# A change to a kernel

A Trainium2 kernel in raw Bass. Each change is traced through the code before it is run; then its result is given, and at the end why.

## The inputs

From the reference program:

~~~python
kernel_name = 'mk_decoder_preln_d2_seqx_r4_e06c68'
~~~

The reference program's inputs, by name, type and shape:

~~~text
x: float32 [16, 128, 256]
ctx_1024: float32 [16, 128, 256]
L0_attn_w_q: float32 [256, 1024]
L0_attn_w_k: float32 [256, 1024]
L0_attn_w_v: float32 [256, 1024]
L0_attn_w_u: float32 [1024, 256]
L0_attn_b_u: float32 [256]
L0_xattn_in_proj_w: float32 [768, 256]
L0_xattn_in_proj_b: float32 [768]
L0_xattn_out_proj_w: float32 [256, 256]
L0_xattn_out_proj_b: float32 [256]
L0_ffn_gamma: float32 [256]
L0_ffn_beta: float32 [256]
L0_ffn_w_q: float32 [2048, 256]
L0_ffn_keys: float32 [8, 64, 2, 128]
L0_ffn_key_in: float32 [4096, 256]
L0_ffn_key_out: float32 [4096, 256]
L1_attn_Wq: float32 [256, 256]
L1_attn_bq: float32 [256]
L1_attn_Wk: float32 [256, 256]
L1_attn_bk: float32 [256]
L1_attn_Wv: float32 [256, 256]
L1_attn_bv: float32 [256]
L1_attn_Wo: float32 [256, 256]
L1_attn_bo: float32 [256]
L1_attn_g: float32 [16]
L1_attn_Wg1: float32 [128, 256]
L1_attn_bg1: float32 [128]
L1_attn_Wg2: float32 [16, 128]
L1_attn_bg2: float32 [16]
L1_xattn_W: float32 [256, 256]
L1_xattn_b: float32 [256]
L1_ffn_gate_w: float32 [16, 256]
L1_ffn_expert_bias: float32 [16]
L1_ffn_w_gate: float32 [16, 256, 256]
L1_ffn_w_up: float32 [16, 256, 256]
L1_ffn_w_down: float32 [16, 256, 256]
L1_ffn_shared_gate_w: float32 [256, 256]
L1_ffn_shared_up_w: float32 [256, 256]
L1_ffn_shared_down_w: float32 [256, 256]
~~~

## The kernel

This version passes the check below. Parts that the changes do not touch are left out, as marked.

~~~python
from contextlib import ExitStack
import concourse.bass as bass
from concourse import mybir
P = 128
D = 256
KD = D // P
NB = 16
PAIRS = NB // 2
NH = 16
UNITS = 8
LN_EPS = 1e-5
NEG = -1.0e30
# ... lines 13 to 22 left out
        self.sem, self.per = sem, per
    def at(self, i, k):
        return self.per * i + k + 1
class Chain:
    def __init__(self, sem, per=None, ahead=0):
        self.sem, self.per, self.ahead, self.i, self.k = sem, per, ahead, 0, 0
# ... lines 29 to 44 left out
        sem = self.ctx.enter_context(self.nc.semaphore(f"{self.tag}_{name}"))
# ... lines 46 to 51 left out
        for sem in self.sems:
# ... lines 53 to 105 left out
    def transposed(self, pe, bank, ident, n, one=None):
# ... lines 107 to 112 left out
class HeadAttention:
    def __init__(self, s, head_dim, ident, mask, attnT, gated=False, vector_copies=()):
# ... lines 115 to 117 left out
        self.rows = 64 if head_dim == 64 else 32
# ... lines 119 to 170 left out
        before = self.probT_ready[u % 2]
# ... lines 172 to 179 left out
    def pe_weighted(self, pe, i, u, par, v_ap):
# ... lines 181 to 185 left out
        for j in range(4):
            h = 4 * g + j
            shared = self.rows == 32
            row = 64 * (h % 2) if not shared else 32 * ((h % self.tile_heads) // 2)
            col = (h // self.tile_heads) % (2 * self.chunk_units if not shared else 2)
            last = pe.matmul(self.out_bank[row:row + self.rows, col * P:(col + 1) * P], v_ap(par, b, h),
# ... lines 192 to 201 left out
    def on_pe(self, pe, i, par, scores, v_ap, before, after):
        for u in range(UNITS):
# ... lines 204 to 211 left out
            after(u)
# ... lines 213 to 234 left out
    def on_act(self, act, i, before, after):
        for u in range(UNITS):
# ... lines 237 to 243 left out
            after(u)
# ... lines 245 to 248 left out
    def on_dve(self, dve, i, par, before, after, gate=None):
        self.links.begin(i)
        for u in range(UNITS):
# ... lines 252 to 264 left out
            after(u)
# ... lines 266 to 268 left out
def stage_causal_attention(nc, x, ident, ones_row, ident_bf, mask_bf, half_mask, x_in, w_q, w_k, w_v, w_u, b_u):
# ... lines 270 to 275 left out
    with ExitStack() as ctx:
        s = Scope(nc, ctx, "a0")
        w_nat = s.sb("w_nat", [P, 3, KD, HW])
        w = [s.sb(f"w_{part}", [P, 3, KD, HW], F32R) for part in ("high", "low")]
        wu = s.sb("wu", [P, MT, D])
        bu = s.sb("bu", [P, D])
        xnT = [s.sb(f"xnT_{part}", [P, KD, 2 * P], F32R) for part in ("high", "low")]
# ... lines 283 to 318 left out
        def _(pe):
            def produce(n, r):
# ... lines 321 to 325 left out
                elif r < 10:
                    which = 0 if r < 6 else 1
                    for m in range(2):
                        t = 2 * ((r - 2) % 4) + m
                        for k in range(KD):
                            last = split_product(pe, bank[:, m * 256:(m + 1) * 256],
                                                 [part[:, which, k, t * P:(t + 1) * P] for part in w],
                                                 [part[:, k, :] for part in xnT], k == 0, k == KD - 1)
                else:
                    b, half = (r - 10) // 2, (r - 10) % 2
                    for k in range(KD):
                        last = split_product(pe, bank[:, :], [part[:, k, b * P:(b + 1) * P] for part in xnT],
                                             [part[:, 2, k, half * 512:(half + 1) * 512] for part in w],
# ... lines 339 to 362 left out
            for i, par in pairs_by_two(pe):
# ... lines 364 to 370 left out
                def after(u):
                    if u == 0 and exists(i + 1):
                        ring.wait_slot(pe, i + 1, 0)
                        ring.wait_slot(pe, i + 1, 1)
                    for r in AFTER.get(u, ()):
                        produce(i + 1, r)
                att.on_pe(pe, i, par, scores, head_values, before, after)
# ... lines 378 to 432 left out
        def _(dve):
# ... lines 434 to 454 left out
            for i, par in pairs_by_two(dve):
# ... lines 456 to 458 left out
                def after(u):
                    if u == 3:
                        ln.statistics(dve, i + 2)
                    if u == 5:
                        ln.apply(dve, i + 2)
                    if u == 7:
                        before(UNITS)
                att.on_dve(dve, i, par, before, after)
# ... lines 467 to 480 left out
        self.bank = [s.ps(f"ring{n}", [P, 512]) for n in range(2)]
# ... lines 482 to 507 left out
class Turner:
# ... lines 509 to 518 left out
    def on_pe(self, pe):
        for n, (blocks, _) in enumerate(self.jobs):
            pe.wait_ge(self.copied[n % 2], n // 2)
            at = 0
            for b in blocks:
                rows = b.shape[0]
                last = pe.transpose(self.banks[n % 2][:, at:at + rows], b, self.ident[0:rows, 0:rows])
                at += rows
# ... lines 527 to 555 left out
def token_major(pe, dst, rows, w):
    for k in range(KD):
        last = pe.matmul(dst, rows(k), w(k), start=(k == 0), stop=(k == KD - 1))
    return last
def stage_chunked_attention(nc, x, ident, ones_row, ident_bf, mask_bf, head_mask, ctx_in, w_in, b_in, w_out, b_out):
    HD = D // NH
    NQ, NK, NV, NO = 0, D, 2 * D, 3 * D
    SLOTS = 5
    AFTER = {0: (2, 3), 7: (4,), 8: (0, 1)}
    with ExitStack() as ctx:
# ... lines 566 to 623 left out
        def _(pe):
# ... lines 625 to 664 left out
            for i, par in pairs_by_two(pe):
# ... lines 666 to 673 left out
                def after(u):
                    if u == 0 and exists(i + 1):
                        ring.wait_slot(pe, i + 1, 0)
                        ring.wait_slot(pe, i + 1, 1)
                    for r in AFTER.get(u, ()):
                        produce(i + (1 if r >= 2 else 2), r)
                att.on_pe(pe, i, par, scores, head_values, before, after)
                after(UNITS)
# ... lines 682 to 710 left out
        def _(dve):
# ... lines 712 to 735 left out
            for i, par in pairs_by_two(dve):
# ... lines 737 to 740 left out
                def after(u):
                    if u == 1:
                        ln.statistics(dve, i + 2)
                    if u == 2:
                        ln.apply(dve, i + 2)
                    if u == 7:
                        before(UNITS)
                att.on_dve(dve, i, par, before, after)
# ... lines 749 to 754 left out
        self.bank = [s.ps(f"ring{n}", [P, 512]) for n in range(2)]
# ... lines 756 to 758 left out
        bank, count = self.slot[name][0], 0
# ... lines 760 to 772 left out
        bank = self.slot[name][0]
# ... lines 774 to 778 left out
        bank = self.slot[name][0]
# ... lines 780 to 784 left out
        bank = self.slot[name][0]
        eng.wait_ge(self.emptied[bank].sem, self._count(i, ahead, name) + 1)
def stage_gated_attention(nc, x, ident, head_mask, w_q, b_q, w_k, b_k, w_v, b_v, w_o, b_o, g_in, w_g1, b_g1, w_g2, b_g2):
# ... lines 788 to 792 left out
    with ExitStack() as ctx:
# ... lines 794 to 848 left out
        residual = [s.counting(f"residual{n}", 1) for n in range(2)]
# ... lines 850 to 901 left out
        def _(pe):
# ... lines 903 to 936 left out
            def scores(n, b, first=False):
                for half in range(2):
# ... lines 939 to 941 left out
                    for t in range(KD):
                        for m in range(2):
                            rows = slice(64 * half + 32 * m, 64 * half + 32 * m + 32)
                            last = pe.matmul(score[half][:, m, t * 2 * P:(t + 1) * 2 * P], kT[rows, b, t, :],
                                             qM[rows, b, t, :, :].rearrange("p a q -> p (a q)"), start=True, stop=True,
                                             skip_group_check=True)
                    last.then_inc(scored.sem, 1)
            def weigh(i, b, par):
                pe.wait_ge(exp_ready.sem, exp_ready.at(i, 2 * b + 2))
                pe.wait_ge(residual[b].sem, residual[b].at(i, 0))
# ... lines 952 to 1051 left out
        def _(dve):
# ... lines 1053 to 1098 left out
            def add_residual(i, b):
# ... lines 1100 to 1102 left out
                dve.tensor_tensor(tile, out[b][:, 0:D], tile, ALU.add).then_inc(residual[b].sem, 1)
# ... lines 1104 to 1333 left out
def stage_product_keys(nc, x, ident, gamma, beta, w_q, keys, key_in, key_out):
    H, NK, TOP = 8, 64, 8
    KW = P
    R = NK // 2
# ... lines 1338 to 1340 left out
    HALF = P // 2
    W_SCALE = 4096.0
    GT = 16
    GU = HALF // GT
    with ExitStack() as ctx:
        s = Scope(nc, ctx, "f")
        hT = s.sb("hT", [P, KD, TOKENS])
        kiT = [s.sb(f"kiT_{part}", [P, KD, SPLIT, P], F32R) for part in ("high", "low")]
        kiT_rest = s.sb("kiT_rest", [P, KD, R - SPLIT, P])
        ko = s.sb("ko", [P, R, D])
        gel = s.sb("gel", [P, R, 2 * P])
# ... lines 1352 to 1354 left out
        with ExitStack() as prep_ctx:
# ... lines 1356 to 1368 left out
            for k in range(KD):
                for r in range(0, R, 4):
                    blocks = [gel[:, r + j, k * P:(k + 1) * P] for j in range(4)]
                    if r < SPLIT:
                        turner.jobs.append((blocks, [part[:, k, r:r + 4, :].rearrange("p r c -> p (r c)") for part in kiT]))
# ... lines 1374 to 1391 left out
            def _(sp):
# ... lines 1393 to 1397 left out
                for b in range(2):
                    sp.dma_start(gel[b * NK:(b + 1) * NK, :, :],
                                 key_in.rearrange("(i r b) d -> b i r d", r=R, b=2)[b]).then_inc(in_loaded, 16)
                for b in range(2):
                    sp.dma_start(ko[b * NK:(b + 1) * NK, :, :],
                                 key_out.rearrange("(i r b) d -> b i r d", r=R, b=2)[b]).then_inc(kept, 16)
# ... lines 1404 to 1478 left out
        hT_pair = [s.sb(f"hT_pair_{part}", [P, KD, 2 * P], F32R) for part in ("high", "low")]
# ... lines 1480 to 1495 left out
        code_twice = s.sb("code_twice", [P, 2, HALF, 2], F16)
        w_twice = s.sb("w_twice", [P, 2, HALF, 2], F16)
        row_hot = s.sb("row_hot", [P, HALF, P], F16)
        col_hot = s.sb("col_hot", [P, 2, HALF, R], F16)
        sim_bank = [s.ps(f"sim{n}", [P, 512]) for n in range(2)]
        act_bank = [s.ps(f"act{n}", [P, 512]) for n in range(2)]
        g_bank = [s.ps(f"g{n}", [P, 512]) for n in range(2)]
        out_bank = s.ps("out", [P, 2, D])
        turn_bank = s.ps("turn", [P, 512])
        iota_made = s.sem("iota_made")
        iota_ready = s.sem("iota_ready")
        xb_ready = s.sem("xb_ready")
        sims_ready = s.sem("sims_ready")
        sims_used = s.counting("sims_used", 1)
        weight_in = s.sem("weight_in")
        weight_exp = s.sem("weight_exp")
        codes_ready = s.sem("codes_ready")
        codes_turned = s.counting("codes_turned", 1)
        codes_copied = s.counting("codes_copied", 1)
        hot_ready = s.sem("hot_ready")
        col_ready = s.counting("col_ready", 1)
        g_ready = [s.counting(f"g_ready{q}", GU) for q in range(2)]
        h_high = s.sem("h_high")
        h_low = s.sem("h_low")
        g_used = [s.counting(f"g_used{q}", GU) for q in range(2)]
        act_ready = [s.sem(f"act_ready{q}") for q in range(2)]
        act_used = [s.counting(f"act_used{q}", R // 4) for q in range(2)]
        out_ready = s.counting("out_ready", 2)
        out_used = [s.counting(f"out_used{t}", 1) for t in range(2)]
        PICK_LINKS, HOT_LINKS = 11, 3
        first_links = Chain(s.sem("first_links"))
        links = Chain(s.sem("links"), 2 * (PICK_LINKS + HOT_LINKS))
        block = s.block()
        @block.gpsimd
        def _(pool):
            pool.iota(ints[:, :], pattern=[[1, P]], base=0, channel_multiplier=0).then_inc(iota_made, 1)
        def weight_bank(m, q):
            return (g_bank if m % 2 == 0 else act_bank)[q]
        def batch_norm(act, n):
            if not exists(n):
                return
            for k in range(KD):
                last = act.activation(xbT[:, k, :], hT[:, k, bass.ds(n * 2 * P, 2 * P)], ACT.Identity,
                                      bias=bn_shift[:, k:k + 1], scale=bn_scale[:, k:k + 1])
            last.then_inc(xb_ready, 1)
            act.copy(hT_pair[0][:, :, :], hT[:, :, bass.ds(n * 2 * P, 2 * P)]).then_inc(h_high, 1)
        @block.tensor
        def _(pe):
            def similarities(i, t, step):
                if not exists(i):
                    return
                n = 2 * i + t
                ax, k = step // 2, step % 2
                if step == 0:
                    pe.wait_ge(xb_ready, i + 1)
                    pe.wait_ge(sims_used.sem, sims_used.at(n, 0))
                last = pe.matmul(sim_bank[ax][:, :], xbT[:, k, t * P:(t + 1) * P],
                                 fused[:, k, ax * 512:(ax + 1) * 512], start=(k == 0), stop=(k == KD - 1))
                if step == 3:
                    last.then_inc(sims_ready, 1)
            def turn_codes(i, t):
                if not exists(i):
                    return
                n = 2 * i + t
                pe.wait_ge(codes_ready, n + 1)
                pe.wait_ge(codes_copied.sem, codes_copied.at(n, 0))
                for m in range(3):
                    last = pe.transpose(turn_bank[:, m * P:(m + 1) * P],
                                        codes[:, m, :, :].rearrange("p a n -> p (a n)"), ident[:, :])
                last.then_inc(codes_turned.sem, 1)
            for step in range(4):
                similarities(0, 0, step)
            pe.wait_ge(kept, 32)
            for i in pairs_but_last(pe):
                def activations(u):
                    q = u % 2
                    pe.wait_ge(act_used[q].sem, act_used[q].at(i, u // 2))
                    for j in range(2):
                        for k in range(KD):
                            dst, r = act_bank[q][:, j * 2 * P:(j + 1) * 2 * P], 2 * u + j
                            if r < SPLIT:
                                last = split_product(pe, dst, [part[:, k, r, :] for part in kiT],
                                                     [part[:, k, :] for part in hT_pair], k == 0, k == KD - 1)
                            else:
# ... lines 1580 to 1615 stand in the diff
                    if u == 1:
# ... lines 1617 to 1627 stand in the diff
                if not exists(i):
                    return
                n = 2 * i + t
                act.wait_ge(weight_in, n + 1)
                act.activation(weight[:, :, :], weight[:, :, :], ACT.Exp).then_inc(weight_exp, 1)
            batch_norm(act, 0)
            exponentials(0, 0)
            for i in pairs_but_last(act):
                act.wait_ge(out_ready.sem, out_ready.at(i, 0))
                for u in range(16):
                    q = u % 2
                    act.wait_ge(act_ready[q], 8 * i + u // 2 + 1)
                    act.activation(gel[:, 2 * u:2 * u + 2, :].rearrange("p r t -> p (r t)"), act_bank[q][:, :],
                                   ACT.Gelu).then_inc(act_used[q].sem, 1)
                    if u == 13:
                        exponentials(i, 1)
                act.wait_ge(sims_ready, 2 * i + 2)
                batch_norm(act, i + 1)
                exponentials(i + 1, 0)
        @block.vector
        def _(dve):
            def choose(chain, i, t):
                if not exists(i):
                    return
                n = 2 * i + t
                dve.wait_ge(sims_ready, n + 1)
                dve.memset(spare[:, :], 0.0)
                for ax in range(2):
                    for h in range(H):
                        last = dve.max(best[:, ax, h, :], sim_bank[ax][:, h * NK:(h + 1) * NK])
                chain.link(dve, last)
                dve.memset(spare[:, :], 0.0)
                for ax in range(2):
                    for h in range(H):
                        last = dve.max_index(best_key[:, ax, h, :], best[:, ax, h, :],
                                             sim_bank[ax][:, h * NK:(h + 1) * NK])
                last.then_inc(sims_used.sem, 1)
                chain.link(dve, dve.tensor_tensor(
                    sums[:, :, :, :], best[:, 0, :, :].unsqueeze(3).broadcast_to([P, H, TOP, TOP]),
                    best[:, 1, :, :].unsqueeze(2).broadcast_to([P, H, TOP, TOP]), ALU.add))
                dve.memset(spare[:, :], 0.0)
                for h in range(H):
                    last = dve.max(pick[:, h, :], sums[:, h, :, :].rearrange("p a b -> p (a b)"))
                chain.link(dve, last)
                dve.tensor_tensor(weight[:, :, :], pick[:, :, :], pick[:, :, 0:1].broadcast_to([P, H, TOP]),
                                  ALU.subtract).then_inc(weight_in, 1)
                for h in range(H):
                    last = dve.max_index(pick_at[:, h, :], pick[:, h, :], sums[:, h, :, :].rearrange("p a b -> p (a b)"))
                chain.link(dve, last)
                dve.tensor_single_scalar(rank[:, 0, :], pick_at[:, :, :].rearrange("p h k -> p (h k)"), 3,
                                         ALU.logical_shift_right)
                chain.link(dve, dve.tensor_single_scalar(rank[:, 1, :], pick_at[:, :, :].rearrange("p h k -> p (h k)"), 7,
                                                         ALU.bitwise_and))
                chain.link(dve, dve.tensor_tensor(
                    match[:, :, :, :].rearrange("p a n k -> p (a n) k"),
                    rank[:, :, :].rearrange("p a n -> p (a n)").unsqueeze(2).broadcast_to([P, 2 * PICKS, TOP]),
                    iota[:, 0:TOP].unsqueeze(1).broadcast_to([P, 2 * PICKS, TOP]), ALU.is_equal))
                mv4 = match[:, :, :, :].rearrange("p a (h n) k -> p (a h) n k", h=H)
                chain.link(dve, dve.tensor_tensor(
                    mv4, mv4, best_key[:, :, :, :].rearrange("p a h k -> p (a h) k").unsqueeze(2)
                    .broadcast_to([P, 2 * H, TOP, TOP]), ALU.mult))
                with nc.allow_low_precision(reason="one key below 64 and seven zeros: exact"):
                    chain.link(dve, dve.tensor_reduce(index[:, :, :].rearrange("p a n -> p (a n)"),
                                                      match[:, :, :, :].rearrange("p a n k -> p (a n) k"), AX.X, ALU.add))
                dve.tensor_scalar(high[:, 0, :], index[:, 1, :], 1, 6, ALU.bitwise_and, ALU.logical_shift_left)
                chain.link(dve, dve.tensor_single_scalar(high[:, 1, :], index[:, 1, :], 1, ALU.logical_shift_right))
                dve.wait_ge(codes_turned.sem, codes_turned.at(n, 0))
                for d in range(2):
                    dve.tensor_tensor(codes[:, 0, d, :], high[:, 0, :], index[:, 0, :], ALU.add)
                    dve.tensor_copy(codes[:, 1, d, :], high[:, 1, :])
                dve.wait_ge(weight_exp, n + 1)
                chain.link(dve, dve.tensor_reduce(weight_sum[:, :], weight[:, :, :], AX.X, ALU.add))
                chain.link(dve, dve.reciprocal(weight_sum[:, :], weight_sum[:, :]))
                for d in range(2):
                    last = dve.scalar_tensor_tensor(
                        codes[:, 2, d, :].rearrange("p (h k) -> p h k", h=H), weight[:, :, :], W_SCALE,
                        weight_sum[:, :].unsqueeze(2).broadcast_to([P, H, TOP]), ALU.mult, ALU.mult)
                last.then_inc(codes_ready, 1)
            def one_hot(chain, i, t):
                if not exists(i):
                    return
                n = 2 * i + t
                dve.wait_ge(codes_turned.sem, codes_turned.at(n, 1))
                dve.wait_ge(g_ready[1].sem, g_ready[1].at(n, 0))
                turned = turn_bank[:, 0:3 * P].rearrange("p (m a t) -> p m a t", m=3, a=2)
                halves = [slice(q * HALF, (q + 1) * HALF) for q in range(2)]
                for q, rows in enumerate(halves):
                    dve.tensor_copy(code_twice[rows, :, :, :],
                                    turned[rows, 0:2, q, :].unsqueeze(3).broadcast_to([HALF, 2, HALF, 2]))
                    last = dve.tensor_copy(w_twice[rows, 0, :, :],
                                           turned[rows, 2, q, :].unsqueeze(2).broadcast_to([HALF, HALF, 2]))
                chain.link(dve, last)
                for q, rows in enumerate(halves):
                    last = dve.tensor_tensor(w_twice[rows, 1, :, :],
                                             turned[rows, 2, q, :].unsqueeze(2).broadcast_to([HALF, HALF, 2]),
                                             w_twice[rows, 0, :, :], ALU.subtract)
                last.then_inc(codes_copied.sem, 1)
                def by_twos(hot):
                    return hot.rearrange("p t (c d) -> p t c d", d=2)
                def per_token(twice, width):
                    return twice.unsqueeze(2).broadcast_to([P, HALF, width // 2, 2])
                def numbers(width):
                    return iota_half[:, 0:width].rearrange("p (c d) -> p c d", d=2).unsqueeze(1) \
                        .broadcast_to([P, HALF, width // 2, 2])
                chain.link(dve, dve.tensor_tensor(by_twos(col_hot[:, 1, :, :]), per_token(code_twice[:, 1, :, :], R), numbers(R),
                                                  ALU.is_equal))
                dve.wait_ge(codes_copied.sem, codes_copied.at(n, 1))
                chain.link(dve, dve.tensor_tensor(by_twos(col_hot[:, 0, :, :]), by_twos(col_hot[:, 1, :, :]),
                                                  per_token(w_twice[:, 0, :, :], R), ALU.mult))
                last = dve.tensor_tensor(by_twos(col_hot[:, 1, :, :]), by_twos(col_hot[:, 1, :, :]),
                                         per_token(w_twice[:, 1, :, :], R), ALU.mult)
                last.then_inc(col_ready.sem, 1)
                dve.tensor_tensor(by_twos(row_hot[:, :, :]), per_token(code_twice[:, 0, :, :], P), numbers(P),
                                  ALU.is_equal).then_inc(hot_ready, 1)
            def apply_weights(i, t):
                n = 2 * i + t
                for q in range(2):
                    dve.wait_ge(act_used[q].sem, act_used[q].at(i, R // 4))
                for m in range(GU):
                    for q in range(2):
                        t0 = t * P + q * HALF + GT * m
                        g = gel[:, :, t0:t0 + GT]
                        dve.wait_ge(g_ready[q].sem, g_ready[q].at(n, m + 1))
                        dve.scalar_tensor_tensor(g, weight_bank(m, q)[:, :].rearrange("p (t r) -> p r t", r=R), 1.0 / W_SCALE, g,
                                                 ALU.mult, ALU.mult).then_inc(g_used[q].sem, 1)
            def residual(i, t):
                dve.wait_ge(out_ready.sem, out_ready.at(i, t + 1))
                xb = x[:, bass.ds(2 * i + t, 1), :].rearrange("p a d -> p (a d)")
                dve.tensor_tensor(xb, out_bank[:, t, :], xb, ALU.add).then_inc(out_used[t].sem, 1)
            dve.wait_ge(iota_made, 1)
            dve.tensor_copy(iota_half[:, :], ints[:, :]).then_inc(iota_ready, 1)
            dve.tensor_copy(iota[:, :], ints[:, :]).then_inc(iota_ready, 1)
            dve.wait_ge(iota_ready, 2)
            def split_pair(i):
                if exists(i):
                    dve.wait_ge(h_high, i + 1)
                    dve.tensor_tensor(hT_pair[1][:, :, :], hT[:, :, bass.ds(i * 2 * P, 2 * P)], hT_pair[0][:, :, :],
                                      ALU.subtract).then_inc(h_low, 1)
            split_pair(0)
            choose(first_links, 0, 0)
            for i in pairs_but_last(dve):
                links.begin(i)
                one_hot(links, i, 0)
                choose(links, i, 1)
# ... lines 1772 to 1779 stand in the diff
                    links.end()
def stage_experts(nc, x, ident, ones_row, gate_w, gate_b, w_gate, w_up, w_down, s_gate, s_up, s_down):
    NE = 16
    TOP = 8
    ROUTE_SCALE = 2.826
    HID = 256
    TOKENS = NB * P
    GROUP = 512
    GROUPS = TOKENS // GROUP
    TAKEN = -3.0e38
    with ExitStack() as ctx:
        s = Scope(nc, ctx, "m")
        gw = s.sb("gw", [NE, D])
        gwT = s.sb("gwT", [P, KD, NE])
        gb_row = s.sb("gb_row", [1, NE])
        gate_bias = s.sb("gate_bias", [P, NE])
        xnT_pair = [s.sb(f"xnT_pair{n}", [P, KD, 2 * P]) for n in range(2)]
        xnT = [s.sb(f"xnT_{part}", [P, KD, TOKENS], F32R) for part in ("high", "low")]
        score = s.sb("score", [P, NB, NE])
        chosen_by = s.sb("chosen_by", [P, NB, NE])
        top = s.sb("top", [P, NB, TOP])
        left = s.sb("left", [P, NB, NE])
        total = s.sb("total", [P, NB])
        combine = s.sb("combine", [P, NB, NE + 1])
        w_nat = s.sb("w_nat", [P, 6, D])
        wT = [[s.sb(f"wT{n}_{part}", [P, 3, KD, HID], F32R) for part in ("high", "low")] for n in range(2)]
        silu = s.sb("silu", [P, 2, GROUP])
        act_up = s.sb("act_up", [P, 2, GROUP])
        hidden = [s.sb(f"hidden_{part}", [P, 2, 2, GROUP], F32R) for part in ("high", "low")]
        ln = LayerNorm(s, x)
        gate_bank = [s.ps(f"gate{n}", [P, GROUP]) for n in range(2)]
        up_bank = [s.ps(f"up{n}", [P, GROUP]) for n in range(2)]
        y_bank = [s.ps(f"y{n}", [P, 2 * D]) for n in range(2)]
        turn_bank = s.ps("turn", [P, 512])
        first_turn_banks = (turn_bank, *y_bank)
        route_bank = s.ps("route", [P, 512])
        loaded = s.sem("loaded")
        gate_T = s.sem("gate_T")
        gate_T_copied = s.sem("gate_T_copied")
        ones_set = s.sem("ones_set")
        pair_turned = s.counting("pair_turned", 1)
        pair_copied = s.counting("pair_copied", 1)
        pair_high = s.counting("pair_high", 1)
        pair_low = s.counting("pair_low", 1)
        logits_ready = s.counting("logits_ready", 1)
        logits_exp = s.sem("logits_exp")
        w_loaded = s.sem("w_loaded")
        w_turned = s.counting("w_turned", 3)
        w_high = s.counting("w_high", 3)
        w_low = s.counting("w_low", 3)
        gate_ready = [s.counting(f"gate_ready{n}", GROUPS) for n in range(2)]
        up_ready = [s.counting(f"up_ready{n}", GROUPS) for n in range(2)]
        silu_ready = [s.counting(f"silu_ready{n}", GROUPS) for n in range(2)]
        product_ready = [s.counting(f"product_ready{n}", GROUPS) for n in range(2)]
        high_ready = [s.counting(f"high_ready{n}", GROUPS) for n in range(2)]
        low_ready = [s.counting(f"low_ready{n}", GROUPS) for n in range(2)]
        y_ready = [s.counting(f"y_ready{n}", GROUPS) for n in range(2)]
        y_added = [s.counting(f"y_added{n}", GROUPS) for n in range(2)]
        route_links = Chain(s.sem("route_links"))
        block = s.block()
        def wait(eng, signal, i, k):
            eng.wait_ge(signal.sem, signal.at(i, k))
        @block.sync
        def _(sp):
            sp.dma_start(gw[:, :], gate_w).then_inc(loaded, 16)
            sp.dma_start(gb_row[:, :], gate_b.rearrange("(a d) -> a d", a=1)).then_inc(loaded, 16)
            def load(parts):
                for m, w in enumerate(parts):
                    sp.dma_start(w_nat[:, 2 * m:2 * m + 2, :], w.rearrange("(t p) n -> p t n", p=P)).then_inc(w_loaded, 16)
            load((s_gate, s_up, s_down))
            with sp.Fori(1, NE + 1) as e:
                wait(sp, w_turned, e, 0)
                load([w[bass.ds(e - 1, 1), :, :].rearrange("a o n -> (a o) n") for w in (w_gate, w_up, w_down)])
            sp.wait_ge(w_loaded, 48 * (NE + 1))
        @block.gpsimd
        def _(pool):
            ln.setup(pool)
            pool.memset(combine[:, :, 0:1], 1.0).then_inc(ones_set, 1)
            with pool.Fori(0, PAIRS) as n:
                ln.root(pool, n)
# ... lines 1860 to 1866 left out
        def turn_weights(pe, e, m, bank=turn_bank):
# ... lines 1868 to 1875 left out
        def expert_on_pe(pe, e, par, last_one=False):
            wait(pe, w_low, e, 3)
            def projection(bank, which, g, m):
                for k in range(KD):
                    last = split_product(pe, bank[:, :], [w[:, which, k, m * P:(m + 1) * P] for w in wT[par]],
                                         [part[:, k, g * GROUP:(g + 1) * GROUP] for part in xnT], k == 0, k == KD - 1)
# ... lines 1882 to 1887 left out
            def down(g):
                for m in range(2):
                    wait(pe, low_ready[m], e, g + 1)
                for n in range(2):
                    wait(pe, y_added[n], e, g)
                    for t in range(2):
                        for k in range(2):
                            at = (2 * n + t) * P
                            last = split_product(pe, y_bank[n][:, t * D:(t + 1) * D],
                                                 [part[:, g % 2, k, at:at + P] for part in hidden],
# ... lines 1898 to 1973 left out
        def _(dve):
# ... lines 1975 to 1983 left out
            def low_part(i):
                wait(dve, pair_high, i, 1)
                high, low = (part[:, :, i * 2 * P:(i + 1) * 2 * P] for part in xnT)
# ... lines 1987 to 2146 left out
~~~

## The check

Each version is built for the chip and then run in the instruction-level simulator with its race detector on. The run must end, and the outputs must be finite and agree with the reference within bounds. A version can fail by a data race, a semaphore race, a deadlock, NaN or inf, wrong values, a read of memory that it has not written, or a refusal by the build. The simulator fills memory that was never written with NaN and refuses most reads of bytes that still belong to an earlier tile. The race detector takes semaphore waits and drains, with what follows from them, as order. Queue order serves between TensorE's matmuls and transposes, except in the row-tile case below; on another engine it does not order a compute instruction's write after an earlier compute instruction's read, whatever the distance. It also counts as data races, when nothing orders them, two engines on one PSUM bank and 32-partition quadrant, reads included; two matmuls from different row tiles of one tiling mode into one bank and quadrant; and two Pool instructions in which different Q7 cores both read or both write the same 16 partitions, the cores being counted from each operand's start partition. A wait on an engine's compute instruction covers its earlier compute instructions. Most reads of SBUF or PSUM bytes last written under another tensor's name are refused, padding included.

## Change 1, to the kernel above

~~~diff
--- before.py
+++ after.py
@@ -1580,36 +1580,42 @@
                                 last = pe.matmul(dst, kiT_rest[:, k, r - SPLIT, :], hT[:, k, bass.ds(i * 2 * P, 2 * P)],
                                                  start=(k == 0), stop=(k == KD - 1))
                     last.then_inc(act_ready[q], 1)
-                def weights(t):
+                def start_weights(t):
                     n = 2 * i + t
                     pe.wait_ge(hot_ready, n + 1)
                     pe.wait_ge(col_ready.sem, col_ready.at(n, 1))
                     for q in range(2):
                         pe.wait_ge(act_used[q].sem, act_used[q].at(i, R // 4))
-                    for m in range(GU):
-                        for q in range(2):
-                            if m >= 2:
-                                pe.wait_ge(g_used[q].sem, g_used[q].at(n, m - 1))
-                        for j in range(GT):
-                            for part in range(2):
-                                for q in range(2):
-                                    rows = slice(q * HALF, (q + 1) * HALF)
-                                    last = pe.matmul(weight_bank(m, q)[:, j * R:(j + 1) * R], row_hot[rows, GT * m + j, :],
-                                                     col_hot[rows, part, GT * m + j, :],
-                                                     start=(part == 0), stop=(part == 1))
-                                    if j == GT - 1 and part == 1:
-                                        last.then_inc(g_ready[q].sem, 1)
-                        if t == 0:
-                            similarities(i + 1, 0, m)
-                def outputs(t):
+                def weight_group(t, m):
+                    n = 2 * i + t
+                    for q in range(2):
+                        if m >= 2:
+                            pe.wait_ge(g_used[q].sem, g_used[q].at(n, m - 1))
+                    for j in range(GT):
+                        for part in range(2):
+                            for q in range(2):
+                                rows = slice(q * HALF, (q + 1) * HALF)
+                                last = pe.matmul(weight_bank(m, q)[:, j * R:(j + 1) * R], row_hot[rows, GT * m + j, :],
+                                                 col_hot[rows, part, GT * m + j, :],
+                                                 start=(part == 0), stop=(part == 1))
+                                if j == GT - 1 and part == 1:
+                                    last.then_inc(g_ready[q].sem, 1)
+                def outputs(t, between):
                     n = 2 * i + t
                     for q in range(2):
                         pe.wait_ge(g_used[q].sem, g_used[q].at(n, GU))
                     pe.wait_ge(out_used[t].sem, out_used[t].at(i, 0))
                     for r in range(R):
+                        between(r)
                         last = pe.matmul(out_bank[:, t, :], gel[:, r, t * P:(t + 1) * P], ko[:, r, :],
                                          start=(r == 0), stop=(r == R - 1))
                     last.then_inc(out_ready.sem, 1)
+                def second_weights(r):
+                    if r == 24:
+                        start_weights(1)
+                        weight_group(1, 0)
+                    if r == 28:
+                        weight_group(1, 1)
                 pe.wait_ge(h_low, i + 1)
                 for u in range(16):
                     activations(u)
@@ -1617,11 +1623,15 @@
                         turn_codes(i, 0)
                     if 4 <= u < 8:
                         similarities(i, 1, u - 4)
-                weights(0)
+                start_weights(0)
+                for m in range(GU):
+                    weight_group(0, m)
+                    similarities(i + 1, 0, m)
                 turn_codes(i, 1)
-                outputs(0)
-                weights(1)
-                outputs(1)
+                outputs(0, second_weights)
+                weight_group(1, 2)
+                weight_group(1, 3)
+                outputs(1, lambda r: None)
         @block.scalar
         def _(act):
             def exponentials(i, t):
@@ -1772,8 +1782,8 @@
                 apply_weights(i, 0)
                 one_hot(links, i, 1)
                 split_pair(i + 1)
+                apply_weights(i, 1)
                 residual(i, 0)
-                apply_weights(i, 1)
                 choose(links, i + 1, 0)
                 residual(i, 1)
                 if exists(i + 1):
~~~

### Trace

**1. The diff, hunk by hunk.**
- Hunk 1 (PE): `weights(t)` is split into `start_weights(t)` (waits on `hot_ready`, `col_ready`, `act_used`) and `weight_group(t, m)` (wait on `g_used`, matmuls into `weight_bank(m, q)`, increment of `g_ready`). `outputs` gains `between(r)`. `second_weights` issues `start_weights(1)` and group (1,0) at r = 24, and group (1,1) at r = 28, inside the accumulation into `out_bank[:, 0, :]`.
- Hunk 2 (PE): the t = 0 groups and `similarities(i + 1, 0, m)` keep their order. Groups (1,2) and (1,3) follow `outputs(0)`.
- Hunk 3 (DVE): `apply_weights(i, 1)` now precedes `residual(i, 0)`.

**2. Constants.** R = 32, HALF = 64, GT = 16, GU = 4. `weight_bank` gives `g_bank[q]` for m = 0, 2 and `act_bank[q]` for m = 1, 3. `out_bank` is [P, 2, 256] fp32, which is 2 KiB per partition: one bank holds both t. With `at(i, k) = per*i + k + 1`, each counter carries one initial count, as `codes_turned.at(n, 1)` after turn n shows; the priming lines are left out. So `at(n, k)` means k increments into round n. No semaphore gains or loses an increment, and no tensor or operand is new.

**3. The t = 0 path.** The old `if t == 0: similarities(i + 1, 0, m)` ran after each group, and the new loop does the same for m = 0..3. The instruction stream is identical here.

**4. Can the waits moved into `outputs(0)` deadlock?** At r = 24 PE waits for `hot_ready >= n+1` and `col_ready.at(n, 1)`, with n = 2i+1.
- These come from `one_hot(links, i, 1)`. It needs `codes_turned.at(n, 1)` from `turn_codes(i, 1)`, issued before `outputs(0)`, and `g_ready[1].at(n, 0)` from the t = 0 groups.
- `one_hot(i, 1)` stands before `residual(i, 0)` on DVE, so it needs no `out_ready`.
- `split_pair(i + 1)` needs `h_high`. ACT reaches `batch_norm(act, i + 1)` after `sims_ready >= 2i+2`, which PE raises at u = 7.
- `apply_weights(i, 1)` needs `g_ready` of groups (1,0) to (1,3). Groups (1,2) and (1,3) wait for `g_used.at(n, 1)` and `.at(n, 2)`, which DVE gives at m = 0 and m = 1.
- `outputs(1)` waits for `out_used[1].at(i, 0)`, from `residual(i-1, 1)` of the previous trip.

Every wait has its producer earlier in a consistent order, so no cycle forms.

**5. Do groups (1,0) and (1,1) overwrite weight banks still being read?** They have no `g_used` wait, since m < 2. `outputs(0)` opens with `pe.wait_ge(g_used[q].sem, g_used[q].at(n, GU))` for n = 2i: values 5, 29 and 61 for i = 0, 3, 7. That covers all four DVE reads of round 2i. ACT's reads of `act_bank` are covered by `act_used[q].at(i, R // 4)` in `start_weights`.

**6. Does interleaving break the accumulation in `out_bank`?** The Trainium skill's page "PSUM — Partial Sum Buffer" states that a first matmul clears the written-bits only in the bank holding its output. The inserted `start=(part == 0)` matmuls target `g_bank` and `act_bank`, so the bits of `out_bank` survive r = 24..31. The two row tiles (q = 0, 1) write different banks.

**7. `gel` during `outputs(0)`.** DVE's `apply_weights(i, 1)` may now start at r = 24. It writes columns `t0 = P + q*64 + 16m`, i.e. 128..255, while PE reads `gel[:, r, 0:128]`. The bytes are disjoint and in SBUF. ACT's next Gelu writes wait on `out_ready.at(i+1, 0)`, both outputs done.

**8. `out_bank`: what kept `residual(i, 0)` apart from `outputs(1)`?** The read is `dve.tensor_tensor(xb, out_bank[:, t, :], xb, ALU.add)`, and the write is `pe.matmul(out_bank[:, t, :], ...)`.
- Old order: `residual(i, 0)` came before `apply_weights(i, 1)`. `outputs(1)` waits on `g_used[q].at(2i+1, GU)`, raised by the last instructions of `apply_weights(i, 1)`. A wait on an engine's compute instruction covers its earlier compute instructions, so the read of half 0 was finished before the first write of half 1.
- New order: the read comes after those increments, so that wait no longer covers it.

**9. Does another wait cover it?** Take i = 0.
- `outputs(1)` waits for `g_used[q] >= 4*1+4+1 = 9` and `out_used[1] >= 1`. The latter is the initial count.
- `residual(0, 0)` increments `out_used[0]`, which PE waits on only in `outputs(0)` of trip 1 (`out_used[0] >= 2`).
- On the DVE side, `residual(0, 0)` waits for `out_ready.at(0, 1) = 2`, raised at the end of `outputs(0)` and long since met. Nothing makes it wait for `outputs(1)`; only `residual(0, 1)` waits for value 3.
- `between` is empty for t = 1 and adds no wait.

Both accesses are therefore released by the same event, the end of `apply_weights(0, 1)`. DVE reads bytes 0..1023 of the bank on all 128 partitions, while PE writes bytes 1024..2047 with 32 matmuls on all four quadrants.

**10. Does disjointness of the columns save it?** The same page of the Trainium skill, "PSUM — Partial Sum Buffer", states that two engines on one bank and quadrant collide even at different addresses. The check counts such a pair as a data race. For i = 3 the waits are `g_used >= 33` and `out_used[1] >= 4` (from `residual(2, 1)`). For i = 7 they are 65 and 8. In each trip the wait names the previous trip's t = 1 read (in trip 0 the initial count), never this trip's t = 0 read. The pair is unordered from trip 0 onward.

**11. The other `out_bank` pair.** `residual(i, 1)` against `outputs(0)` of trip i+1: that call waits on `g_used.at(2i+2, GU)`, raised by `apply_weights(i+1, 0)`, which is later on DVE than `residual(i, 1)`. This pair is ordered.

**12. Neighbours on DVE.** `residual(i, 0)` touches `x` block 2i and `out_bank`. `apply_weights` touches `gel` and the weight banks, and `choose` touches `sim_bank` and its own tiles. No same-engine hazard arises from the swap. Bits cleared by `start=(r == 0)` of t = 1 leave the data of half 0 intact, so values alone would not show the fault.

**13. Weighing.** The build sees the same operands and space. Steps 4 to 7, 11 and 12 close on named waits or disjoint storage. The swap in hunk 3 removes the only order between DVE's read of `out_bank[:, 0, :]` and PE's writes to `out_bank[:, 1, :]` in one bank. The missing order does not depend on the schedule and appears at i = 0. The forecast is a data race, reported as a PSUM bank conflict between `residual(0, 0)` and the first matmul of `outputs(1)`.

Verdict before the run: it fails with a data race (chance of passing: 4 in 100).

### Result

The version failed with a data race.

~~~text
PsumBankConflict: PSUM bank conflict (core 0): PE WRITE(f_out) and the earlier DVE READ(f_out) both use PSUM bank 6, partitions 0-31, and nothing orders them: the earlier instruction is DVE instruction #1070 and engine PE is only synchronized with DVE instructions through #1069.
Prior Instruction I-6920 : DVE TensorTensor out=[dt.float32@g_x_set:R[DVE_tmp_6925][[4608, 128], [1, 256]]] in=[dt.float32@f_out_set:[[512, 128], [1, 256]], dt.float32@g_x_set:R[DVE_tmp_6925][[4608, 128], [1, 256]]] op=AluOpType.add  update:S[f_out_used0]++1
Current Instruction I-5630 :  PE Matmult wait:S[f_out_used1]>=R[PE_tmp_4801] out=[dt.float32@f_out_set+256:[[512, 128], [1, 256]]] in=[dt.float32@f_ko_set:[[8192, 128], [1, 256]], dt.float32@f_gel_set+128:[[8192, 128], [1, 128]]] start_tensor_calc=True stop_tensor_calc=False tile_size=(128, 128) tile_position=(0, 0) 
~~~

## Trying a fix

Steps 8 to 10 found this fault. DVE instruction #1070, I-6920, is `residual(0, 0)` reading `f_out`; PE knows DVE only through #1069, before that read. I-5630 writes at `f_out_set+256`, bank 6, after waiting on `f_out_used1` alone. `outputs(1)` must also wait for this trip's `out_used[0]`, keeping the new DVE order.

~~~diff
--- before.py
+++ after.py
@@ -1606,4 +1606,6 @@
                         pe.wait_ge(g_used[q].sem, g_used[q].at(n, GU))
                     pe.wait_ge(out_used[t].sem, out_used[t].at(i, 0))
+                    if t == 1:
+                        pe.wait_ge(out_used[0].sem, out_used[0].at(i, 1))
                     for r in range(R):
                         between(r)
~~~

The added wait asks `out_used[0]` for i + 2, which `residual(i, 0)` supplies: 2 at i = 0 and 9 at i = 7. That residual needs only `out_ready` from `outputs(0)` and DVE work whose producers PE issues before `outputs(1)`, so no cycle forms. The next increment comes a trip later, ordered after this wait. No storage or increment is added. What remains is a second fault hidden behind the first, which steps 4 to 7 make unlikely. Chance of passing: 94 in 100.

The patched version passed the check.

The run confirms that the fault is gone under the check, by a single hunk; the patched version was not run on a chip. The patch cures it, keeps the whole change, and gives up only overlap of `residual(i, 0)` with `outputs(1)`. "`f_out_used1` alone" is false: `outputs(1)` also waits on `g_used`. "needs only" omits ACT's `act_used`, `weight_exp` and `h_high`, on which DVE waits before that residual. Trip 0 and the values 2 and 9 rest on left-out lines.

## Why change 1 failed

By the Trainium skill's page "PSUM — Partial Sum Buffer", two engines on one bank and quadrant collide even on disjoint columns. Before the change `residual(i, 0)` preceded `apply_weights(i, 1)`, so PE's wait `g_used[q].at(n, GU)` covered the read. A chip is harmed whenever read and writes overlap in time: by that page this raises `PSUM_COLLISION` (status 1004), and colliding readers mostly get wrong data.

The trace in hindsight. Steps 8 to 10 decided it. The counts 5, 29, 61, 9, 33 and 65 recompute correctly.

Step 12 is false for a chip in "values alone would not show the fault": colliding readers mostly get wrong data.

Step 2's initial count rested on left-out priming lines, and the i = 7 values of steps 5 and 10 on the left-out `pairs_but_last`. The message names the pair but not the trip; trip 0 is likely. The patched version keeps the groups interleaved at r = 24 and r = 28, which supports steps 5 to 7 under the check.

To carry over. When two calls on one engine swap places, list the waits of other engines that covered the moved instruction only because a later instruction on its queue raised their semaphore. For PSUM, test this per bank and quadrant, including slices such as `out_bank[:, t, :]` that share a bank.
